# Embedding features kept as one fp32 tile: pair dot products done by single fp32 matmuls, one-hot halves summed in PSUM, and the Vector engine's residue pass and its semaphore removed

A Trainium2 kernel in raw Bass, reviewed for correctness before it was run.

## The reference

~~~python
import numpy as np
import jax
import jax.numpy as jnp
def _softmax(x, axis=-1):
    return jax.nn.softmax(x, axis=axis)
def _gelu(x):
    return jax.nn.gelu(x, approximate=True)
def _silu(x):
    return jax.nn.silu(x)
def _sigmoid(x):
    return jax.nn.sigmoid(x)
def _layernorm(x, axis=-1, eps=1e-05):
    m = jnp.mean(x, axis=axis, keepdims=True)
    v = jnp.var(x, axis=axis, keepdims=True)
    return (x - m) / jnp.sqrt(v + eps)
def _scatter_add(tgt, idx, src, axis=0):
    return tgt.at[idx].add(src)
def _segment_sum(src, seg, n):
    return jax.ops.segment_sum(src, seg, n)
kernel_name = 'mk_dlrm_tower_d1_rec_r8_786a94'
def setup_inputs(seed: int=0):
    np.random.seed(seed)
    _w = jnp.asarray
    def _rec_inputs():
        import jax
        import jax.numpy as jnp
        _tk = jax.random.key(seed)
        dense_ctx = jax.random.normal(jax.random.fold_in(_tk, 190), (2048, 16), jnp.float32)
        ids = jnp.stack([jax.random.randint(jax.random.fold_in(_tk, 200 + f), (2048,), 0, v, jnp.int32) for f, v in enumerate([12500, 12500, 125000, 12500, 1000, 1250, 1250, 12500, 1250, 12500, 1250, 1250, 12500, 1000, 1250, 12500, 1250, 12500, 1000, 1000, 1250, 1000, 1000, 1000, 1250, 1250, 1250])], axis=1)
        tbl_0 = 0.05 * jax.random.normal(jax.random.fold_in(_tk, 500 + 0), (12500, 128), jnp.float32)
        tbl_1 = 0.05 * jax.random.normal(jax.random.fold_in(_tk, 500 + 1), (12500, 128), jnp.float32)
        tbl_2 = 0.05 * jax.random.normal(jax.random.fold_in(_tk, 500 + 2), (125000, 128), jnp.float32)
        tbl_3 = 0.05 * jax.random.normal(jax.random.fold_in(_tk, 500 + 3), (12500, 128), jnp.float32)
        tbl_4 = 0.05 * jax.random.normal(jax.random.fold_in(_tk, 500 + 4), (1000, 128), jnp.float32)
        tbl_5 = 0.05 * jax.random.normal(jax.random.fold_in(_tk, 500 + 5), (1250, 128), jnp.float32)
        tbl_6 = 0.05 * jax.random.normal(jax.random.fold_in(_tk, 500 + 6), (1250, 128), jnp.float32)
        tbl_7 = 0.05 * jax.random.normal(jax.random.fold_in(_tk, 500 + 7), (12500, 128), jnp.float32)
        tbl_8 = 0.05 * jax.random.normal(jax.random.fold_in(_tk, 500 + 8), (1250, 128), jnp.float32)
        tbl_9 = 0.05 * jax.random.normal(jax.random.fold_in(_tk, 500 + 9), (12500, 128), jnp.float32)
        tbl_10 = 0.05 * jax.random.normal(jax.random.fold_in(_tk, 500 + 10), (1250, 128), jnp.float32)
        tbl_11 = 0.05 * jax.random.normal(jax.random.fold_in(_tk, 500 + 11), (1250, 128), jnp.float32)
        tbl_12 = 0.05 * jax.random.normal(jax.random.fold_in(_tk, 500 + 12), (12500, 128), jnp.float32)
        tbl_13 = 0.05 * jax.random.normal(jax.random.fold_in(_tk, 500 + 13), (1000, 128), jnp.float32)
        tbl_14 = 0.05 * jax.random.normal(jax.random.fold_in(_tk, 500 + 14), (1250, 128), jnp.float32)
        tbl_15 = 0.05 * jax.random.normal(jax.random.fold_in(_tk, 500 + 15), (12500, 128), jnp.float32)
        tbl_16 = 0.05 * jax.random.normal(jax.random.fold_in(_tk, 500 + 16), (1250, 128), jnp.float32)
        tbl_17 = 0.05 * jax.random.normal(jax.random.fold_in(_tk, 500 + 17), (12500, 128), jnp.float32)
        tbl_18 = 0.05 * jax.random.normal(jax.random.fold_in(_tk, 500 + 18), (1000, 128), jnp.float32)
        tbl_19 = 0.05 * jax.random.normal(jax.random.fold_in(_tk, 500 + 19), (1000, 128), jnp.float32)
        tbl_20 = 0.05 * jax.random.normal(jax.random.fold_in(_tk, 500 + 20), (1250, 128), jnp.float32)
        tbl_21 = 0.05 * jax.random.normal(jax.random.fold_in(_tk, 500 + 21), (1000, 128), jnp.float32)
        tbl_22 = 0.05 * jax.random.normal(jax.random.fold_in(_tk, 500 + 22), (1000, 128), jnp.float32)
        tbl_23 = 0.05 * jax.random.normal(jax.random.fold_in(_tk, 500 + 23), (1000, 128), jnp.float32)
        tbl_24 = 0.05 * jax.random.normal(jax.random.fold_in(_tk, 500 + 24), (1250, 128), jnp.float32)
        tbl_25 = 0.05 * jax.random.normal(jax.random.fold_in(_tk, 500 + 25), (1250, 128), jnp.float32)
        tbl_26 = 0.05 * jax.random.normal(jax.random.fold_in(_tk, 500 + 26), (1250, 128), jnp.float32)
        _rk = jax.random.fold_in(_tk, 7)
        W_top1 = 0.0521996 * jax.random.normal(jax.random.fold_in(_tk, 801), (367, 512), jnp.float32)
        W_top2 = 0.0441942 * jax.random.normal(jax.random.fold_in(_tk, 802), (512, 256), jnp.float32)
        W_top3 = 0.0625 * jax.random.normal(jax.random.fold_in(_tk, 803), (256, 1), jnp.float32)
        b_top1 = jnp.zeros((512,), jnp.float32)
        b_top2 = jnp.zeros((256,), jnp.float32)
        return (dense_ctx, ids, tbl_0, tbl_1, tbl_2, tbl_3, tbl_4, tbl_5, tbl_6, tbl_7, tbl_8, tbl_9, tbl_10, tbl_11, tbl_12, tbl_13, tbl_14, tbl_15, tbl_16, tbl_17, tbl_18, tbl_19, tbl_20, tbl_21, tbl_22, tbl_23, tbl_24, tbl_25, tbl_26, W_top1, b_top1, W_top2, b_top2, W_top3)
    dense_ctx, ids, tbl_0, tbl_1, tbl_2, tbl_3, tbl_4, tbl_5, tbl_6, tbl_7, tbl_8, tbl_9, tbl_10, tbl_11, tbl_12, tbl_13, tbl_14, tbl_15, tbl_16, tbl_17, tbl_18, tbl_19, tbl_20, tbl_21, tbl_22, tbl_23, tbl_24, tbl_25, tbl_26, W_top1, b_top1, W_top2, b_top2, W_top3 = _rec_inputs()
    def _L0_rec_setup():
        import jax, jax.numpy as jnp
        import numpy as np
        def _tri_indices(num_feas):
            return np.array([i * num_feas + j for j in range(1, num_feas) for i in range(j)], dtype=np.int32)
        key = jax.random.key(seed)
        batch, num_feas, embed_dim = (2048, 27, 128)
        inputs = jax.random.normal(key, (batch, num_feas, embed_dim), dtype=jnp.float32)
        return {'inputs': inputs, 'num_feas': num_feas}
    _L0_rec_all = _L0_rec_setup()
    _L0_rec_in = {k: v for k, v in _L0_rec_all.items() if k in ()}
    del _L0_rec_all
    return {'dense_ctx': dense_ctx, 'ids': ids, 'tbl_0': tbl_0, 'tbl_1': tbl_1, 'tbl_2': tbl_2, 'tbl_3': tbl_3, 'tbl_4': tbl_4, 'tbl_5': tbl_5, 'tbl_6': tbl_6, 'tbl_7': tbl_7, 'tbl_8': tbl_8, 'tbl_9': tbl_9, 'tbl_10': tbl_10, 'tbl_11': tbl_11, 'tbl_12': tbl_12, 'tbl_13': tbl_13, 'tbl_14': tbl_14, 'tbl_15': tbl_15, 'tbl_16': tbl_16, 'tbl_17': tbl_17, 'tbl_18': tbl_18, 'tbl_19': tbl_19, 'tbl_20': tbl_20, 'tbl_21': tbl_21, 'tbl_22': tbl_22, 'tbl_23': tbl_23, 'tbl_24': tbl_24, 'tbl_25': tbl_25, 'tbl_26': tbl_26, 'W_top1': W_top1, 'b_top1': b_top1, 'W_top2': W_top2, 'b_top2': b_top2, 'W_top3': W_top3}
def reference(dense_ctx, ids, tbl_0, tbl_1, tbl_2, tbl_3, tbl_4, tbl_5, tbl_6, tbl_7, tbl_8, tbl_9, tbl_10, tbl_11, tbl_12, tbl_13, tbl_14, tbl_15, tbl_16, tbl_17, tbl_18, tbl_19, tbl_20, tbl_21, tbl_22, tbl_23, tbl_24, tbl_25, tbl_26, W_top1, b_top1, W_top2, b_top2, W_top3):
    import jax
    import jax.numpy as jnp
    def _L0_rec_ref(inputs, num_feas):
        import jax, jax.numpy as jnp
        import numpy as np
        def _tri_indices(num_feas):
            return np.array([i * num_feas + j for j in range(1, num_feas) for i in range(j)], dtype=np.int32)
        dot = jnp.einsum('bnd,bmd->bnm', inputs, inputs)
        idx = jnp.asarray(_tri_indices(num_feas))
        flat = dot.reshape(inputs.shape[0], num_feas * num_feas)
        return flat[:, idx]
    e = jnp.stack([tbl_0[ids[:, 0]], tbl_1[ids[:, 1]], tbl_2[ids[:, 2]], tbl_3[ids[:, 3]], tbl_4[ids[:, 4]], tbl_5[ids[:, 5]], tbl_6[ids[:, 6]], tbl_7[ids[:, 7]], tbl_8[ids[:, 8]], tbl_9[ids[:, 9]], tbl_10[ids[:, 10]], tbl_11[ids[:, 11]], tbl_12[ids[:, 12]], tbl_13[ids[:, 13]], tbl_14[ids[:, 14]], tbl_15[ids[:, 15]], tbl_16[ids[:, 16]], tbl_17[ids[:, 17]], tbl_18[ids[:, 18]], tbl_19[ids[:, 19]], tbl_20[ids[:, 20]], tbl_21[ids[:, 21]], tbl_22[ids[:, 22]], tbl_23[ids[:, 23]], tbl_24[ids[:, 24]], tbl_25[ids[:, 25]], tbl_26[ids[:, 26]]], axis=1)
    z = _L0_rec_ref(e, 27)
    z = z.reshape(z.shape[0], -1)
    h = jnp.concatenate([z, dense_ctx], axis=1)
    h = jnp.maximum(h @ W_top1 + b_top1, 0.0)
    h = jnp.maximum(h @ W_top2 + b_top2, 0.0)
    y = h @ W_top3
    return y
_drawn_inputs = setup_inputs
def setup_inputs(seed=0):
    import zlib
    import numpy as np
    out = dict(_drawn_inputs(seed))
    spreads = {'b_top1': (0.0, 0.1), 'b_top2': (0.0, 0.1)}
    factors = {}
    for name, (base, spread) in spreads.items():
        noise = np.random.default_rng([zlib.crc32(name.encode()), seed]).standard_normal(out[name].shape)
        drawn = base * np.exp(spread * noise) if base else spread * noise
        out[name] = jnp.asarray(drawn.astype(out[name].dtype))
    for name, factor in factors.items():
        out[name] = (out[name] * factor).astype(out[name].dtype)
    return out
~~~

## The kernel before

This version passed the check below.

~~~python
from contextlib import ExitStack
import concourse.bass as bass
from concourse import mybir
P = 128
F32 = mybir.dt.float32
F32R = mybir.dt.float32r
I32 = mybir.dt.int32
ONE_HOT = (4, 13, 18, 19, 20, 21, 22, 23)
ROWS_PER_CHUNK = 125
ALU = mybir.AluOpType
ACT = mybir.ActivationFunctionType
def dlrm_tower(nc, dense, ids, idsT, tables, w1, b1, w2, b2, w3, y):
    B, FEATS = ids.shape
    D = tables[0].shape[1]
    DENSE = dense.shape[1]
    H1, H2 = w2.shape
    FLAT = w1.shape[0]
    PAIRS = FEATS * (FEATS - 1) // 2
    assert D == P and FLAT == PAIRS + DENSE
    TILE = P
    TT = 4
    BLOCK = TILE * TT
    BLOCKS = B // BLOCK
    ROWS = 32
    J = P // ROWS
    G = BLOCK // J
    GT = TILE // J
    N = FEATS - 1
    PER_BANK = 4
    GATHERED = [f for f in range(FEATS) if f not in ONE_HOT]
    GF = len(GATHERED)
    QUADS = -(-GF // PER_BANK)
    HALF = BLOCK // 2
    HT = HALF // TILE
    O = len(ONE_HOT)
    R = ROWS_PER_CHUNK
    CHUNKS = [tables[f].shape[0] // R for f in ONE_HOT]
    MAXC = max(CHUNKS)
    GROUP = 2
    GROUPS = [c // GROUP for c in CHUNKS]
    GROUP_AT = [sum(GROUPS[:o]) for o in range(O + 1)]
    GH = GROUP_AT[O]
    SLOTS = 6
    ID_SLOTS = O // 2
    O_FIRST = O // 2
    O_AHEAD = 1
    STEPS = O + HT * QUADS
    STAGES = 4
    assert all(tables[f].shape[0] == R * c and c % GROUP == 0 for f, c in zip(ONE_HOT, CHUNKS))
    assert 2 * GH % SLOTS == 0 and max(GROUPS) * O_AHEAD <= SLOTS
    UNIT = 2 * PER_BANK
    UNITS = GT // UNIT
    ZB = -(-N // PER_BANK)
    KC = -(-FLAT // P)
    C1 = H1 // P
    C2 = H2 // P
    def quad(q):
        return GATHERED[q * PER_BANK:(q + 1) * PER_BANK]
    assert all(quad(q)[-1] - quad(q)[0] == len(quad(q)) - 1 for q in range(QUADS))
    def one_hot_step(o):
        return o if o < O_FIRST else o + QUADS
    def quad_step(t, q):
        return O_FIRST + q if t == 0 else O + QUADS + q
    ctx = ExitStack()
    with ctx:
        def sb(name, shape, dt=F32):
            return ctx.enter_context(nc.sbuf_tensor(name, shape, dt))
        def ps(name, shape):
            return ctx.enter_context(nc.psum_tensor(name, shape, F32))
        def sem(name):
            return ctx.enter_context(nc.semaphore(name))
        idx = sb("idx", [P, TT, FEATS], I32)
        emb = sb("emb", [P, 2, GF, D])
        tbl_parts = sb("tbl_parts", [R, 2, sum(CHUNKS), D], F32R)
        ids_rows = sb("ids_rows", [R, ID_SLOTS, HALF], I32)
        one_hot = sb("one_hot", [R, SLOTS, GROUP, HALF], F32R)
        row_i = sb("row_i", [R, MAXC], I32)
        row_of = sb("row_of", [R, MAXC])
        embT = sb("embT", [P, 2, 2, TILE, ROWS], F32R)
        gram = sb("gram", [P, N, G])
        flatT = sb("flatT", [P, KC, BLOCK])
        h1T = sb("h1T", [P, C1, BLOCK])
        y_sb = sb("y_sb", [1, BLOCK])
        w1_sb = sb("w1_sb", [P, KC, H1])
        w2_sb = sb("w2_sb", [P, C1, H2])
        w3_sb = sb("w3_sb", [P, C2])
        b1_sb = sb("b1_sb", [P, C1])
        b2_sb = sb("b2_sb", [P, C2])
        ident = sb("ident", [P, P])
        flat = h1T[:, :, :].rearrange("p c n -> p (c n)")[:, 0:J * FLAT].rearrange("p (j k) -> p j k", j=J)
        h2T = flatT
        embT_feats = embT[:, :, :, :, :].rearrange("p t k c f -> p t k f c")
        gram_flat = gram[0:R, :, :].rearrange("p n g -> p (n g)")
        stage = [gram_flat[:, 0:MAXC * D], gram_flat[:, MAXC * D:2 * MAXC * D],
                 h1T[0:R, :, :].rearrange("p c n -> p (c n)")[:, 0:MAXC * D],
                 flatT[0:R, :, :].rearrange("p c n -> p (c n)")[:, 0:MAXC * D]]
        part_at = [sum(CHUNKS[:o]) for o in range(O)]
        embT_ps = [ps(f"embT_ps{i}", [P, 512]) for i in range(2)]
        gram_ps = [ps(f"gram_ps{i}", [P, 2, 512]) for i in range(2)]
        late_ps = [ps(f"late_ps{i}", [P, 512]) for i in range(2)]
        ident_zeroed = sem("ident_zeroed")
        ident_ready = sem("ident_ready")
        pad_zeroed = sem("pad_zeroed")
        weights_loaded = sem("weights_loaded")
        idx_loaded = [sem(f"idx_loaded{t}") for t in range(TT)]
        gathered = [[sem(f"gathered{b}_{q}") for q in range(QUADS)] for b in range(2)]
        gather_allowed = sem("gather_allowed")
        turned = sem("turned")
        rows_numbered = sem("rows_numbered")
        row_of_ready = sem("row_of_ready")
        staged = [sem(f"staged{i}") for i in range(STAGES)]
        high_ready = sem("high_ready")
        low_ready = sem("low_ready")
        ids_loaded = [sem(f"ids_loaded{i}") for i in range(ID_SLOTS)]
        one_hot_built = sem("one_hot_built")
        one_hot_used = sem("one_hot_used")
        embT_ready = sem("embT_ready")
        embT_low_ready = sem("embT_low_ready")
        dotted = sem("dotted")
        gram_ready = sem("gram_ready")
        z_turned = sem("z_turned")
        flat_ready = sem("flat_ready")
        dense_loaded = sem("dense_loaded")
        flat_turned = sem("flat_turned")
        flatT_ready = sem("flatT_ready")
        h1_summed = sem("h1_summed")
        h1_ready = sem("h1_ready")
        h2_summed = sem("h2_summed")
        h2_ready = sem("h2_ready")
        y_summed = sem("y_summed")
        y_ready = sem("y_ready")
        y_stored = sem("y_stored")
        block = ctx.enter_context(nc.Block())
        def each_block(eng, body):
            body(0)
            with eng.Fori(1, BLOCKS) as s:
                body(s)
        def first(s):
            return isinstance(s, int) and s == 0
        @block.sync
        def _(sp):
            def load_idx(s, t):
                if not first(s):
                    sp.wait_ge(turned, QUADS * (TT * (s - 1) + t + 1))
                sp.dma_start(idx[:, t, :], ids[bass.ds(s * BLOCK + t * TILE, TILE), :]).then_inc(idx_loaded[t], 16)
            def load_ids(s, half):
                for o, f in enumerate(ONE_HOT):
                    if not (first(s) and half == 0 and o < ID_SLOTS):
                        sp.wait_ge(one_hot_built, GH * (2 * s + half - (o < ID_SLOTS)) +
                                   GROUP_AT[(o - ID_SLOTS) % O + 1])
                    src = idsT[f:f + 1, bass.ds(s * BLOCK + half * HALF, HALF)].to_broadcast([R, HALF])
                    sp.dma_start(ids_rows[:, o % ID_SLOTS, :], src).then_inc(ids_loaded[o % ID_SLOTS], 16)
            def load_dense(s):
                if not first(s):
                    sp.wait_ge(h2_summed, C2 * s)
                src = dense[bass.ds(s * BLOCK, BLOCK), :].rearrange("(g j) f -> g j f", j=J)
                sp.dma_start(flat[:, :, PAIRS:FLAT], src).then_inc(dense_loaded, 16)
            load_idx(0, 0)
            load_ids(0, 0)
            for t in range(1, TT):
                load_idx(0, t)
            for k in range(KC):
                rows = min(P, FLAT - k * P)
                sp.dma_start(w1_sb[0:rows, k, :], w1[k * P:k * P + rows, :]).then_inc(weights_loaded, 16)
            sp.dma_start(w2_sb[:, :, :], w2.rearrange("(k p) n -> p k n", p=P)).then_inc(weights_loaded, 16)
            sp.dma_start(w3_sb[:, :], w3).then_inc(weights_loaded, 16)
            sp.dma_start(b1_sb[:, :], b1).then_inc(weights_loaded, 16)
            sp.dma_start(b2_sb[:, :], b2).then_inc(weights_loaded, 16)
            load_ids(0, 1)
            sp.wait_ge(low_ready, O)
            load_dense(0)
            with sp.Fori(1, BLOCKS) as s:
                for half in range(2):
                    for t in range(half * HT, (half + 1) * HT):
                        load_idx(s, t)
                    load_ids(s, half)
                load_dense(s)
        @block.gpsimd
        def _(pool):
            pool.memset(ident[:, :], 0.0).then_inc(ident_zeroed, 1)
            pool.wait_ge(ident_zeroed, 1)
            pool.affine_select(out=ident[:, :], in_=ident[:, :], compare_op=ALU.not_equal, fill=1.0, base=0,
                               pattern=[[-1, P]], channel_multiplier=1).then_inc(ident_ready, 1)
            pool.iota(row_i[:, :], pattern=[[R, MAXC]], base=0, channel_multiplier=1).then_inc(rows_numbered, 1)
            def gathers(s):
                for t in range(TT):
                    pool.wait_ge(idx_loaded[t], 16 * (s + 1))
                    for q in range(QUADS):
                        if not (first(s) and t < 2):
                            pool.wait_ge(turned, QUADS * (TT * s + t - 2) + q + 1)
                        pool.sem_inc(gather_allowed, 1)
                        for i, f in enumerate(quad(q)):
                            pool.indirect_dma_start(
                                emb[:, t % 2, q * PER_BANK + i, :], None, tables[f][:, :],
                                bass.IndirectOffsetOnAxis(ap=idx[:, t, f:f + 1], axis=0),
                            ).then_inc(gathered[t % 2][q], 16)
            each_block(pool, gathers)
        @block.tensor
        def _(pe):
            pe.wait_ge(ident_ready, 1)
            pe.wait_ge(pad_zeroed, 2)
            turned_steps = [quad_step(t, q) for t in range(HT) for q in range(QUADS)]
            def bank_free(s, half, step):
                if first(s) and half == 0 and step < 2:
                    return
                before = (step - 2) % STEPS
                behind = 2 * s + half - (step < 2)
                if before in turned_steps:
                    pe.wait_ge(embT_low_ready, HT * QUADS * behind + turned_steps.index(before) + 1)
                else:
                    pe.wait_ge(embT_ready, STEPS * behind + before + 1)
            def read_one_hot(s, half, o):
                step = one_hot_step(o)
                bank_free(s, half, step)
                if first(s) and half == 0:
                    pe.wait_ge(low_ready, o + 1)
                for i in range(GROUPS[o]):
                    k = GROUP_AT[o] + i
                    pe.wait_ge(one_hot_built, GH * (2 * s + half) + k + 1)
                    for c in range(GROUP):
                        chunk = i * GROUP + c
                        for part in range(2):
                            last = pe.matmul(embT_ps[(half * STEPS + step) % 2][:, part * HALF:(part + 1) * HALF],
                                             tbl_parts[:, part, part_at[o] + chunk, :],
                                             one_hot[:, (half * GH + k) % SLOTS, c, :],
                                             start=(chunk == 0 and part == 0), skip_group_check=True,
                                             stop=(chunk == CHUNKS[o] - 1 and part == 1))
                    last.then_inc(one_hot_used, 1)
            def turn(s, t):
                half = t // HT
                for q in range(QUADS):
                    step = quad_step(t % HT, q)
                    pe.wait_ge(gathered[t % 2][q], 16 * len(quad(q)) * (2 * s + t // 2 + 1))
                    bank_free(s, half, step)
                    for i in range(len(quad(q))):
                        last = pe.transpose(embT_ps[(half * STEPS + step) % 2][:, i * P:(i + 1) * P],
                                            emb[:, t % 2, q * PER_BANK + i, :], ident[:, :])
                    last.then_inc(turned, 1)
            def dots(s, t):
                for u in range(UNITS):
                    if not (first(s) and t == 0 and u < 2):
                        pe.wait_ge(gram_ready, UNITS * (TT * s + t) + u - 1)
                    for i in range(UNIT):
                        c = (u * UNIT + i) * J
                        high, low = (embT[:, t % 2, part, c:c + J, :] for part in range(2))
                        high_right, low_right = high[:, :, 1:FEATS], low[:, :, 1:FEATS]
                        o = gram_ps[u % 2][:, i // PER_BANK, (i % PER_BANK) * J * N:(i % PER_BANK + 1) * J * N]
                        pe.matmul(o, high, high_right, start=True, stop=False)
                        pe.matmul(o, high, low_right, start=False, stop=False)
                        last = pe.matmul(o, low, high_right, start=False, stop=True)
                    last.then_inc(dotted, 1)
            def turn_dots(s):
                pe.wait_ge(gram_ready, UNITS * TT * (s + 1))
                if not first(s):
                    pe.wait_ge(y_ready, s)
                for z in range(ZB):
                    if z >= 2:
                        pe.wait_ge(flat_ready, ZB * s + z - 1)
                    for i, n in enumerate(range(z * PER_BANK, min(N, (z + 1) * PER_BANK))):
                        last = pe.transpose(late_ps[z % 2][:, i * P:(i + 1) * P], gram[:, n, :], ident[:, :])
                    last.then_inc(z_turned, 1)
            def turn_flat(s):
                pe.wait_ge(flat_ready, ZB * (s + 1))
                pe.wait_ge(dense_loaded, 16 * (s + 1))
                for k in range(KC):
                    rows = min(P, FLAT - k * P)
                    if k >= 2:
                        pe.wait_ge(flatT_ready, KC * s + k - 1)
                    for j in range(J):
                        last = pe.transpose(late_ps[(ZB + k) % 2][0:rows, j * P:(j + 1) * P],
                                            flat[:, j, k * P:k * P + rows], ident[:, :])
                    last.then_inc(flat_turned, 1)
            def layer1(s):
                pe.wait_ge(flatT_ready, KC * (s + 1))
                for c in range(C1):
                    if c >= 2:
                        pe.wait_ge(h1_ready, C1 * s + c - 1)
                    for k in range(KC):
                        rows = min(P, FLAT - k * P)
                        last = pe.matmul(late_ps[(ZB + KC + c) % 2][:, :], w1_sb[0:rows, k, c * P:(c + 1) * P],
                                         flatT[0:rows, k, :], start=(k == 0), stop=(k == KC - 1))
                    last.then_inc(h1_summed, 1)
            def layer2(s):
                pe.wait_ge(h1_ready, C1 * (s + 1))
                for c in range(C2):
                    for k in range(C1):
                        last = pe.matmul(late_ps[(ZB + KC + C1 + c) % 2][:, :], w2_sb[:, k, c * P:(c + 1) * P],
                                         h1T[:, k, :], start=(k == 0), stop=(k == C1 - 1))
                    last.then_inc(h2_summed, 1)
            def layer3(s):
                pe.wait_ge(h2_ready, C2 * (s + 1))
                for k in range(C2):
                    last = pe.matmul(late_ps[(ZB + KC + C1 + C2) % 2][0:1, :], w3_sb[:, k:k + 1], h2T[:, k, :],
                                     start=(k == 0), stop=(k == C2 - 1))
                last.then_inc(y_summed, 1)
            def body(s):
                for half in range(2):
                    for o in range(O_FIRST):
                        read_one_hot(s, half, o)
                    if half == 0 and not first(s):
                        turn_dots(s - 1)
                    turn(s, half * HT)
                    for o in range(O_FIRST, O):
                        read_one_hot(s, half, o)
                    turn(s, half * HT + 1)
                    if not first(s):
                        if half == 0:
                            turn_flat(s - 1)
                        else:
                            layer2(s - 1)
                    pe.wait_ge(embT_ready, STEPS * (2 * s + half + 1))
                    pe.wait_ge(embT_low_ready, HT * QUADS * (2 * s + half + 1))
                    dots(s, half * HT)
                    dots(s, half * HT + 1)
                    if not first(s):
                        if half == 0:
                            layer1(s - 1)
                        else:
                            layer3(s - 1)
                if first(s):
                    pe.wait_ge(weights_loaded, 16 * (KC + 4))
            each_block(pe, body)
            turn_dots(BLOCKS - 1)
            turn_flat(BLOCKS - 1)
            layer1(BLOCKS - 1)
            layer2(BLOCKS - 1)
            layer3(BLOCKS - 1)
        @block.vector
        def _(dve):
            for b in range(2):
                dve.memset(embT[:, b, :, :, FEATS:ROWS].bitcast(F32), 0.0).then_inc(pad_zeroed, 1)
            dve.wait_ge(rows_numbered, 1)
            dve.tensor_copy(row_of[:, :], row_i[:, :]).then_inc(row_of_ready, 1)
            dve.wait_ge(row_of_ready, 1)
            def split_low(o):
                at = slice(part_at[o], part_at[o] + CHUNKS[o])
                raw = stage[o % STAGES][:, 0:CHUNKS[o] * D].rearrange("p (c d) -> p c d", d=D)
                dve.wait_ge(high_ready, o + 1)
                dve.tensor_tensor(tbl_parts[:, 1, at, :], raw, tbl_parts[:, 0, at, :].bitcast(F32),
                                  ALU.subtract).then_inc(low_ready, 1)
            def build(s, half, o):
                dve.wait_ge(ids_loaded[o % ID_SLOTS], 16 * (2 * (2 * s + half) + o // ID_SLOTS + 1))
                for i in range(GROUPS[o]):
                    k = GROUP_AT[o] + i
                    if not (first(s) and half == 0 and k < SLOTS):
                        dve.wait_ge(one_hot_used, GH * (2 * s + half) + k - SLOTS + 1)
                    for c in range(GROUP):
                        chunk = i * GROUP + c
                        last = dve.tensor_scalar(one_hot[:, (half * GH + k) % SLOTS, c, :], ids_rows[:, o % ID_SLOTS, :],
                                                 row_of[:, chunk:chunk + 1], None, ALU.is_equal)
                    last.then_inc(one_hot_built, 1)
            def turned_low(s, t):
                half = t // HT
                for q in range(QUADS):
                    step = quad_step(t % HT, q)
                    n = len(quad(q))
                    f = slice(quad(q)[0], quad(q)[0] + n)
                    dve.wait_ge(embT_ready, STEPS * (2 * s + half) + step + 1)
                    dve.tensor_tensor(
                        embT_feats[:, t % 2, 1, f, :],
                        embT_ps[(half * STEPS + step) % 2][:, 0:n * P].rearrange("p (f c) -> p f c", f=n),
                        embT_feats[:, t % 2, 0, f, :].bitcast(F32), ALU.subtract).then_inc(embT_low_ready, 1)
            def copy_dots(s):
                if not first(s):
                    dve.wait_ge(h2_summed, C2 * s)
                for z in range(ZB):
                    dve.wait_ge(z_turned, ZB * s + z + 1)
                    for i, n in enumerate(range(z * PER_BANK + 1, min(N, (z + 1) * PER_BANK) + 1)):
                        at = n * (n - 1) // 2
                        last = dve.tensor_copy(
                            flat[:, :, at:at + n],
                            late_ps[z % 2][:, i * P:(i + 1) * P].rearrange("p (j m) -> p j m", j=J)[:, :, 0:n])
                    last.then_inc(flat_ready, 1)
            def body(s):
                for half in range(2):
                    for o in range(O):
                        if first(s) and half == 0:
                            split_low(o)
                        build(s, half, o)
                        if o == O_FIRST - 1 + O_AHEAD:
                            if half == 0 and not first(s):
                                copy_dots(s - 1)
                            turned_low(s, half * HT)
                    turned_low(s, half * HT + 1)
            each_block(dve, body)
            copy_dots(BLOCKS - 1)
        @block.scalar
        def _(act):
            SPLIT_AHEAD = 2
            def load_table(o):
                f = ONE_HOT[o]
                act.dma_start(stage[o % STAGES][:, 0:CHUNKS[o] * D].rearrange("p (c d) -> p c d", d=D),
                              tables[f].rearrange("(c p) d -> p c d", p=R)).then_inc(staged[o % STAGES], 16)
            def split_high(o):
                raw = stage[o % STAGES][:, 0:CHUNKS[o] * D].rearrange("p (c d) -> p c d", d=D)
                act.wait_ge(staged[o % STAGES], 16 * (o // STAGES + 1))
                act.copy(tbl_parts[:, 0, part_at[o]:part_at[o] + CHUNKS[o], :], raw).then_inc(high_ready, 1)
            def copy_one_hot(s, half, o):
                step = one_hot_step(o)
                act.wait_ge(one_hot_used, GH * (2 * s + half) + GROUP_AT[o + 1])
                act.copy(embT_feats[:, :, :, ONE_HOT[o], :],
                         embT_ps[(half * STEPS + step) % 2][:, :].rearrange("p (k t c) -> p t k c", k=2, t=HT),
                         ).then_inc(embT_ready, 1)
            def copy_turned(s, t):
                half = t // HT
                for q in range(QUADS):
                    step = quad_step(t % HT, q)
                    n = len(quad(q))
                    act.wait_ge(turned, QUADS * (TT * s + t) + q + 1)
                    act.copy(embT_feats[:, t % 2, 0, quad(q)[0]:quad(q)[0] + n, :],
                             embT_ps[(half * STEPS + step) % 2][:, 0:n * P].rearrange("p (f c) -> p f c", f=n),
                             ).then_inc(embT_ready, 1)
            def copy_gram(s, t):
                if t == 0 and not first(s):
                    act.wait_ge(z_turned, ZB * s)
                for u in range(UNITS):
                    act.wait_ge(dotted, UNITS * (TT * s + t) + u + 1)
                    g = t * GT + u * UNIT
                    for j in range(J):
                        rows = slice(j * ROWS, (j + 1) * ROWS)
                        src = gram_ps[u % 2][rows, :, 0:PER_BANK * J * N].rearrange(
                            "p b (g j n) -> p b g j n", g=PER_BANK, j=J)[:, :, :, j, :]
                        dst = gram[rows, :, g:g + UNIT].rearrange("p n (b g) -> p b g n", b=2)
                        last = act.copy(dst, src)
                    last.then_inc(gram_ready, 1)
            def copy_flat(s):
                for k in range(KC):
                    rows = min(P, FLAT - k * P)
                    act.wait_ge(flat_turned, KC * s + k + 1)
                    act.copy(flatT[0:rows, k, :], late_ps[(ZB + k) % 2][0:rows, :]).then_inc(flatT_ready, 1)
            def relu1(s):
                for c in range(C1):
                    act.wait_ge(h1_summed, C1 * s + c + 1)
                    act.activation(h1T[:, c, :], late_ps[(ZB + KC + c) % 2][:, :], ACT.Relu,
                                   bias=b1_sb[:, c:c + 1]).then_inc(h1_ready, 1)
            def relu2(s):
                for c in range(C2):
                    act.wait_ge(h2_summed, C2 * s + c + 1)
                    act.activation(h2T[:, c, :], late_ps[(ZB + KC + C1 + c) % 2][:, :], ACT.Relu,
                                   bias=b2_sb[:, c:c + 1]).then_inc(h2_ready, 1)
            def store(s):
                act.wait_ge(y_summed, s + 1)
                if not first(s):
                    act.wait_ge(y_stored, 16 * s)
                act.copy(y_sb[0:1, :].rearrange("a (g j) -> a j g", j=J),
                         late_ps[(ZB + KC + C1 + C2) % 2][0:1, :].rearrange("a (j g) -> a j g", j=J),
                         ).then_inc(y_ready, 1)
                act.wait_ge(y_ready, s + 1)
                act.dma_start(y[bass.ds(s * BLOCK, BLOCK), :].rearrange("n a -> a n"),
                              y_sb[0:1, :]).then_inc(y_stored, 16)
            def body(s):
                for half in range(2):
                    if not (first(s) and half == 0):
                        act.wait_ge(dotted, UNITS * HT * (2 * s + half))
                    for o in range(O):
                        if first(s) and half == 0:
                            if o + SPLIT_AHEAD < O:
                                split_high(o + SPLIT_AHEAD)
                        copy_one_hot(s, half, o)
                        if first(s) and half == 0 and o + STAGES < O:
                            load_table(o + STAGES)
                        if o == O_FIRST - 1:
                            copy_turned(s, half * HT)
                    copy_turned(s, half * HT + 1)
                    if not first(s):
                        if half == 0:
                            copy_flat(s - 1)
                        else:
                            relu2(s - 1)
                    if first(s) and half == 0:
                        act.wait_ge(low_ready, O)
                    copy_gram(s, half * HT)
                    copy_gram(s, half * HT + 1)
                    if not first(s):
                        if half == 0:
                            relu1(s - 1)
                        else:
                            store(s - 1)
                if first(s):
                    act.wait_ge(weights_loaded, 16 * (KC + 4))
            for o in range(STAGES):
                load_table(o)
            for o in range(SPLIT_AHEAD):
                split_high(o)
            each_block(act, body)
            copy_flat(BLOCKS - 1)
            relu1(BLOCKS - 1)
            relu2(BLOCKS - 1)
            store(BLOCKS - 1)
            act.wait_ge(y_stored, 16 * BLOCKS)
def kernel(**inputs):
    import numpy as np
    import concourse.bacc as bacc
    from concourse.bass_utils import run_bass_kernel_spmd
    arrays = {name: np.ascontiguousarray(a) for name, a in inputs.items()}
    for name in ("b_top1", "b_top2", "W_top3"):
        arrays[name] = np.ascontiguousarray(arrays[name].reshape(-1, P).T)
    arrays["idsT"] = np.ascontiguousarray(arrays["ids"].T)
    nc = bacc.Bacc("TRN2", target_bir_lowering=False, num_devices=1)
    ap = {name: nc.dram_tensor(f"in_{name}", a.shape, mybir.dt.from_np(a.dtype), kind="ExternalInput").ap()
          for name, a in arrays.items()}
    feats = arrays["ids"].shape[1]
    y = nc.dram_tensor("out_y", (arrays["ids"].shape[0], 1), F32, kind="ExternalOutput").ap()
    dlrm_tower(nc, ap["dense_ctx"], ap["ids"], ap["idsT"], [ap[f"tbl_{f}"] for f in range(feats)], ap["W_top1"], ap["b_top1"],
               ap["W_top2"], ap["b_top2"], ap["W_top3"], y)
    r = run_bass_kernel_spmd(nc, [{f"in_{name}": a for name, a in arrays.items()}], core_ids=[0])
    return r.results[0]["out_y"]
~~~

## The change

The earlier version held every transposed embedding as a float32r high part and low part and formed each pair product with three float32r matmuls. This version keeps `embT` as one fp32 tile and forms each product with one fp32 matmul. The one-hot lookups now add table high and low parts in the same PSUM columns, so ScalarE copies out a finished fp32 value. The VectorE subtraction pass, its semaphore and half of the `embT` space go away.

~~~diff
--- before.py
+++ after.py
@@ -42,13 +42,12 @@
     GH = GROUP_AT[O]
     SLOTS = 6
     ID_SLOTS = O // 2
     O_FIRST = O // 2
-    O_AHEAD = 1
     STEPS = O + HT * QUADS
     STAGES = 4
     assert all(tables[f].shape[0] == R * c and c % GROUP == 0 for f, c in zip(ONE_HOT, CHUNKS))
-    assert 2 * GH % SLOTS == 0 and max(GROUPS) * O_AHEAD <= SLOTS
+    assert 2 * GH % SLOTS == 0
     UNIT = 2 * PER_BANK
     UNITS = GT // UNIT
     ZB = -(-N // PER_BANK)
     KC = -(-FLAT // P)
@@ -75,9 +74,9 @@
         ids_rows = sb("ids_rows", [R, ID_SLOTS, HALF], I32)
         one_hot = sb("one_hot", [R, SLOTS, GROUP, HALF], F32R)
         row_i = sb("row_i", [R, MAXC], I32)
         row_of = sb("row_of", [R, MAXC])
-        embT = sb("embT", [P, 2, 2, TILE, ROWS], F32R)
+        embT = sb("embT", [P, 2, TILE, ROWS])
         gram = sb("gram", [P, N, G])
         flatT = sb("flatT", [P, KC, BLOCK])
         h1T = sb("h1T", [P, C1, BLOCK])
         y_sb = sb("y_sb", [1, BLOCK])
@@ -88,9 +87,9 @@
         b2_sb = sb("b2_sb", [P, C2])
         ident = sb("ident", [P, P])
         flat = h1T[:, :, :].rearrange("p c n -> p (c n)")[:, 0:J * FLAT].rearrange("p (j k) -> p j k", j=J)
         h2T = flatT
-        embT_feats = embT[:, :, :, :, :].rearrange("p t k c f -> p t k f c")
+        embT_feats = embT[:, :, :, :].rearrange("p t c f -> p t f c")
         gram_flat = gram[0:R, :, :].rearrange("p n g -> p (n g)")
         stage = [gram_flat[:, 0:MAXC * D], gram_flat[:, MAXC * D:2 * MAXC * D],
                  h1T[0:R, :, :].rearrange("p c n -> p (c n)")[:, 0:MAXC * D],
                  flatT[0:R, :, :].rearrange("p c n -> p (c n)")[:, 0:MAXC * D]]
@@ -114,9 +113,8 @@
         ids_loaded = [sem(f"ids_loaded{i}") for i in range(ID_SLOTS)]
         one_hot_built = sem("one_hot_built")
         one_hot_used = sem("one_hot_used")
         embT_ready = sem("embT_ready")
-        embT_low_ready = sem("embT_low_ready")
         dotted = sem("dotted")
         gram_ready = sem("gram_ready")
         z_turned = sem("z_turned")
         flat_ready = sem("flat_ready")
@@ -198,18 +196,11 @@
         @block.tensor
         def _(pe):
             pe.wait_ge(ident_ready, 1)
             pe.wait_ge(pad_zeroed, 2)
-            turned_steps = [quad_step(t, q) for t in range(HT) for q in range(QUADS)]
             def bank_free(s, half, step):
-                if first(s) and half == 0 and step < 2:
-                    return
-                before = (step - 2) % STEPS
-                behind = 2 * s + half - (step < 2)
-                if before in turned_steps:
-                    pe.wait_ge(embT_low_ready, HT * QUADS * behind + turned_steps.index(before) + 1)
-                else:
-                    pe.wait_ge(embT_ready, STEPS * behind + before + 1)
+                if not (first(s) and half == 0 and step < 2):
+                    pe.wait_ge(embT_ready, STEPS * (2 * s + half) + step - 1)
             def read_one_hot(s, half, o):
                 step = one_hot_step(o)
                 bank_free(s, half, step)
                 if first(s) and half == 0:
@@ -219,12 +210,12 @@
                     pe.wait_ge(one_hot_built, GH * (2 * s + half) + k + 1)
                     for c in range(GROUP):
                         chunk = i * GROUP + c
                         for part in range(2):
-                            last = pe.matmul(embT_ps[(half * STEPS + step) % 2][:, part * HALF:(part + 1) * HALF],
+                            last = pe.matmul(embT_ps[(half * STEPS + step) % 2][:, 0:HALF],
                                              tbl_parts[:, part, part_at[o] + chunk, :],
                                              one_hot[:, (half * GH + k) % SLOTS, c, :],
-                                             start=(chunk == 0 and part == 0), skip_group_check=True,
+                                             start=(chunk == 0 and part == 0),
                                              stop=(chunk == CHUNKS[o] - 1 and part == 1))
                     last.then_inc(one_hot_used, 1)
             def turn(s, t):
                 half = t // HT
@@ -241,14 +232,11 @@
                     if not (first(s) and t == 0 and u < 2):
                         pe.wait_ge(gram_ready, UNITS * (TT * s + t) + u - 1)
                     for i in range(UNIT):
                         c = (u * UNIT + i) * J
-                        high, low = (embT[:, t % 2, part, c:c + J, :] for part in range(2))
-                        high_right, low_right = high[:, :, 1:FEATS], low[:, :, 1:FEATS]
                         o = gram_ps[u % 2][:, i // PER_BANK, (i % PER_BANK) * J * N:(i % PER_BANK + 1) * J * N]
-                        pe.matmul(o, high, high_right, start=True, stop=False)
-                        pe.matmul(o, high, low_right, start=False, stop=False)
-                        last = pe.matmul(o, low, high_right, start=False, stop=True)
+                        last = pe.matmul(o, embT[:, t % 2, c:c + J, :], embT[:, t % 2, c:c + J, 1:FEATS],
+                                         start=True, stop=True)
                     last.then_inc(dotted, 1)
             def turn_dots(s):
                 pe.wait_ge(gram_ready, UNITS * TT * (s + 1))
                 if not first(s):
@@ -308,9 +296,8 @@
                             turn_flat(s - 1)
                         else:
                             layer2(s - 1)
                     pe.wait_ge(embT_ready, STEPS * (2 * s + half + 1))
-                    pe.wait_ge(embT_low_ready, HT * QUADS * (2 * s + half + 1))
                     dots(s, half * HT)
                     dots(s, half * HT + 1)
                     if not first(s):
                         if half == 0:
@@ -327,9 +314,9 @@
             layer3(BLOCKS - 1)
         @block.vector
         def _(dve):
             for b in range(2):
-                dve.memset(embT[:, b, :, :, FEATS:ROWS].bitcast(F32), 0.0).then_inc(pad_zeroed, 1)
+                dve.memset(embT[:, b, :, FEATS:ROWS], 0.0).then_inc(pad_zeroed, 1)
             dve.wait_ge(rows_numbered, 1)
             dve.tensor_copy(row_of[:, :], row_i[:, :]).then_inc(row_of_ready, 1)
             dve.wait_ge(row_of_ready, 1)
             def split_low(o):
@@ -348,19 +335,8 @@
                         chunk = i * GROUP + c
                         last = dve.tensor_scalar(one_hot[:, (half * GH + k) % SLOTS, c, :], ids_rows[:, o % ID_SLOTS, :],
                                                  row_of[:, chunk:chunk + 1], None, ALU.is_equal)
                     last.then_inc(one_hot_built, 1)
-            def turned_low(s, t):
-                half = t // HT
-                for q in range(QUADS):
-                    step = quad_step(t % HT, q)
-                    n = len(quad(q))
-                    f = slice(quad(q)[0], quad(q)[0] + n)
-                    dve.wait_ge(embT_ready, STEPS * (2 * s + half) + step + 1)
-                    dve.tensor_tensor(
-                        embT_feats[:, t % 2, 1, f, :],
-                        embT_ps[(half * STEPS + step) % 2][:, 0:n * P].rearrange("p (f c) -> p f c", f=n),
-                        embT_feats[:, t % 2, 0, f, :].bitcast(F32), ALU.subtract).then_inc(embT_low_ready, 1)
             def copy_dots(s):
                 if not first(s):
                     dve.wait_ge(h2_summed, C2 * s)
                 for z in range(ZB):
@@ -376,13 +352,10 @@
                     for o in range(O):
                         if first(s) and half == 0:
                             split_low(o)
                         build(s, half, o)
-                        if o == O_FIRST - 1 + O_AHEAD:
-                            if half == 0 and not first(s):
-                                copy_dots(s - 1)
-                            turned_low(s, half * HT)
-                    turned_low(s, half * HT + 1)
+                        if half == 0 and o == O_FIRST and not first(s):
+                            copy_dots(s - 1)
             each_block(dve, body)
             copy_dots(BLOCKS - 1)
         @block.scalar
         def _(act):
@@ -397,18 +370,18 @@
                 act.copy(tbl_parts[:, 0, part_at[o]:part_at[o] + CHUNKS[o], :], raw).then_inc(high_ready, 1)
             def copy_one_hot(s, half, o):
                 step = one_hot_step(o)
                 act.wait_ge(one_hot_used, GH * (2 * s + half) + GROUP_AT[o + 1])
-                act.copy(embT_feats[:, :, :, ONE_HOT[o], :],
-                         embT_ps[(half * STEPS + step) % 2][:, :].rearrange("p (k t c) -> p t k c", k=2, t=HT),
+                act.copy(embT_feats[:, :, ONE_HOT[o], :],
+                         embT_ps[(half * STEPS + step) % 2][:, 0:HALF].rearrange("p (t c) -> p t c", t=HT),
                          ).then_inc(embT_ready, 1)
             def copy_turned(s, t):
                 half = t // HT
                 for q in range(QUADS):
                     step = quad_step(t % HT, q)
                     n = len(quad(q))
                     act.wait_ge(turned, QUADS * (TT * s + t) + q + 1)
-                    act.copy(embT_feats[:, t % 2, 0, quad(q)[0]:quad(q)[0] + n, :],
+                    act.copy(embT_feats[:, t % 2, quad(q)[0]:quad(q)[0] + n, :],
                              embT_ps[(half * STEPS + step) % 2][:, 0:n * P].rearrange("p (f c) -> p f c", f=n),
                              ).then_inc(embT_ready, 1)
             def copy_gram(s, t):
                 if t == 0 and not first(s):
~~~

## The check

The check is the build for the chip, then a run in the instruction-level simulator with its race detector on. The run must end, and the outputs must be finite and agree with the reference within bounds. The ways it can end:

A. it passes
B. a data race: two accesses to the same memory (SBUF, PSUM or DRAM) that nothing orders, a PSUM bank conflict among them
C. a semaphore race: a wait that different increments can meet, or an increment or clear that is not ordered with a wait and can change what the wait sees
D. deadlock or hang: instructions wait on each other for ever, whether the build finds the cycle, the simulator stops, or the run times out
E. NaN or inf turns up in an output or on the way
F. wrong values: finite, but they differ from the reference by more than the check allows
G. a read of memory that was never written or still holds another tile's data, or an access out of bounds
H. the build refuses the kernel: no space, an operand or instruction that the hardware rules do not allow, or a check of the builder such as low-precision accumulation
I. the chip stops the program with an error

## The review, before the run

**Constants.** There are 19 gathered features, so `QUADS` = 5, `O` = 8, `HT` = 2 and `STEPS` = 18. `GROUPS` = 4,4,4,4,5,4,4,4, so `GH` = 33. `BLOCKS` = 4, `UNITS` = 4, `ZB` = 7.

**embT_ps banks, the main risk.** PE writes them and only ScalarE reads them now. `STEPS` is even, so the bank is `step % 2` and its last use is two steps back. `bank_free` waits for `STEPS * (2 * s + half) + step - 1`, which means all steps up to `step - 2` have been copied. At half 1, step 0, it waits for 17, which covers step 16.

This needs `embT_ready` to rise in step order. ScalarE runs one-hot 0–3 (steps 0–3), quads of the first tile (4–8), one-hot 4–7 (9–12), then quads of the second tile (13–17). PE uses the same order. Every increment comes from ScalarE, so no other increment can satisfy a wait. With the VectorE reader gone, no second engine reads these banks.

**One-hot accumulation.** Both parts now target `[:, 0:HALF]`. `start` is true only for chunk 0, part 0, and `stop` only for the last chunk, part 1. No other matmul enters the bank between them. There is one open group per bank, so dropping `skip_group_check` is right. The sum is high + low plus zeros, which recovers the fp32 row to rounding. The copy reads only the 256 written columns, so columns 256–511 are never read stale.

**embT.** ScalarE writes it after `act.wait_ge(dotted, UNITS * HT * (2 * s + half))`. PE reads it after `embT_ready` reaches `STEPS * (2 * s + half + 1)`, which covers all 18 writes of the half. Pads 27–31 are zeroed for both tiles, and PE waits `pad_zeroed` 2. No feature column is unwritten: 19 quad columns plus 8 one-hot columns.

**Shapes.** `embT_feats` is `p t f c`. The one-hot destination `[P, 2, 128]` matches the source `(t c)`, and column n belongs to tile n // 128. Quad copies are `[P, n, 128]` on both sides.

**Dots.** The stationary operand has 4×32 = 128 columns and the moving operand 4×26 = 104. Four outputs fill 416 of 512 fp32 in a bank. Each is its own start/stop group, so a later `start` clears bits but not data. Both operands are F32, as in `layer1`. Precision is no worse than the three-product form, which dropped low×low.

**Ordering lost with the VectorE pass.** The deleted `embT_ready` waits might have ordered something else, so the remaining chains matter.
- Staging reuse: PE waits `low_ready` o+1 before using table o, and ScalarE waits `one_hot_used` before `load_table(o + STAGES)`.
- `gram` and `flatT` aliases of staging: ScalarE still waits `low_ready` O. `load_dense(0)` does too.
- `flat` over `h1T`: `copy_dots` waits `h2_summed`.
- `one_hot` slots: `build` still waits `one_hot_used`, and 66 % 6 = 0 keeps slot numbers steady across trips.
- `ids_rows`: SP still waits `one_hot_built`.

**Deadlock.** `copy_dots(s - 1)` still follows `build(4)`. That build covers groups 16–20 and needs at most 15 used groups. PE frees 16 in one-hot 0–3 before it enters `turn_dots`, so both sides meet. In the first half, `split_low(6)` needs `split_high(6)`, which ScalarE runs after `copy_turned(0)`. That copy depends only on PE steps 4–8. VectorE now waits on less, so no new cycle appears. The removed `O_AHEAD` assertion guarded the deleted pass; the `copy_dots` placement still meets its bound (5 ≤ 6).

**Leftovers.** No use of `O_AHEAD`, `embT_low_ready`, `turned_steps` or the fifth `embT` dimension remains. SBUF use falls by 32 KiB per partition, and PSUM stays at 8 banks.

**Least trusted place.** The rewritten `bank_free` together with the merged one-hot group; both work out above. A smaller doubt is the fp32 matmul with a three-dimensional moving operand. The same pattern was accepted as float32r, and fp32 matmuls are already used in the layers.

Chances: A 94%, B 2%, C 0.5%, D 1%, E 0.3%, F 0.7%, G 0.5%, H 0.8%, I 0.2%.

Forecast: A

## The result

The version passed the check.

## Which parts matter

Each of these was run through the same check:

- the change without its part at lines 118 to 226 (from `embT_low_ready = sem("embT_low_ready")`) of the kernel before: deadlocked ("DeadlockException: Deadlock detected! / simulate(): machine quiescent with 32 timeline(s) still parked — deadlock: /   core 0 I-1011: parked on DeviceAcquire { device: Engine { engine: PE, component: WAIT_STAGE }, role: OTHER, parts: DeviceParts { mask: 65535, mode: 0 } }")

## Why

**The bank handover and its one reader.** Each step uses bank `step % 2` of `embT_ps`. Before, a turned bank had two readers, ScalarE's copy and VectorE's subtraction, so `bank_free` waited on `embT_low_ready` for those steps.

With the subtraction gone, ScalarE is the only reader. The new wait is `pe.wait_ge(embT_ready, STEPS * (2 * s + half) + step - 1)`. After step k of a half, the count is `STEPS * (2 * s + half) + k + 1`. The previous user of the bank is step − 2, so `step - 1` is exactly the right value.

At step 0 of a later half it asks for one less than a multiple of 18, which covers step 16 of the half before. PE and ScalarE walk the steps in the same order, and ScalarE alone raises the semaphore. Asking for `step - 2` would let PE write a bank whose copy is unfinished (not run).

**The run with a part left out.** Lines 118 to 226 hold the semaphore's declaration, the body of `bank_free` and the changed lines of the one-hot matmul. With these left as before and the rest changed, the simulator deadlocked.

Reading the code gives the cause. The turned steps are 4–8 and 13–17. On PE, `read_one_hot` for o = 0 to 3 comes first, then `turn(s, t)` for the first tile. At q = 2, step 6, `before` is 4, so the old body waits for `embT_low_ready` to reach 1.

The only code that raised it was `turned_low` on VectorE, which the rest of the change deletes. PE therefore waits for an increment that no engine will issue.

The other engines stop behind PE. ScalarE, in `copy_turned`, waits for a third `turned`. VectorE waits for the 17th `one_hot_used` to build group 22, and PE has given 16. The tool message names an instruction parked on PE's `WAIT_STAGE`. That fits, but it does not name the semaphore.

**One-hot accumulation.** Both parts now add into `[:, 0:HALF]` with `start=(chunk == 0 and part == 0)`. Every other chunk adds zero to a column whose id it does not hold, so the sum is high plus low.

On a chip, if `start` had been set for both parts of chunk 0, the low part would have replaced the high part for every id below 125 (not run). Each bank holds one group at a time, so `skip_group_check` is not needed.

**The embT tile.** ScalarE rewrites it only after `act.wait_ge(dotted, UNITS * HT * (2 * s + half))`. PE reads it only after `pe.wait_ge(embT_ready, STEPS * (2 * s + half + 1))`. Nineteen gathered and eight one-hot columns fill 0–26, and the two memsets fill 27–31.

**Pair products.** Each product is one matmul with `start=True, stop=True`. Four outputs of 104 columns share a bank. A later `start` clears written-bits but leaves the finished numbers, as the Trainium skill's PSUM page states.

**VectorE's freedom.** Without its waits on `embT_ready`, `build` is still held by `one_hot_used` and `ids_loaded`. `copy_dots(s - 1)` keeps its place after build 4, which needs 15 used groups while PE has freed 16 before `turn_dots`.

**Not settled.** Only one partial run is shown. It shows that the rest of the change cannot go in with this region left as before; that the waits are the reason comes from reading the code. It does not test the accumulation flags, the tile's ordering or the numerics one by one. The margin of the numeric check is not printed.

## On a chip

The pass does not show that PE and ScalarE never meet in one PSUM bank on silicon, where the PSUM page of the Trainium skill says such a meeting raises an error and can spoil data; in `embT_ps` the code's `bank_free` wait on PE and ScalarE's waits on `one_hot_used` and `turned` are what keep them apart. Nothing shown gives the speed of the single fp32 pair matmul on a chip, or how its rounding there compares with the simulator's.

## The review in hindsight

The forecast was right. The deciding step was the count in the `embT_ps` paragraph: `step - 1` covers every copy up to step − 2, both engines follow one step order, and "Every increment comes from ScalarE". The place named least trusted, `bank_free` with the merged one-hot group, is the region whose omission deadlocked in the partial run. The leftovers check, that no use of `embT_low_ready` remains, closed that failure by reading.

Two steps were thinner than they look. "The sum is high + low plus zeros, which recovers the fp32 row to rounding" and "Precision is no worse than the three-product form" were stated without a figure for how float32r rounds; the pass is consistent with both but measures neither, and the argument rested on assumption. The deadlock paragraph says that the turned copy "depends only on PE steps 4–8", yet PE must first finish one-hot steps 0–3, which need VectorE's builds of groups 0–15. Those builds do not wait on that copy, so the conclusion stands.

## What to carry to other kernels

When a pass on one engine is deleted, search for every wait on the semaphore it raised and work out which remaining readers and writers each still has to order; the partial run, with one set of such waits left behind, deadlocked. Recompute the new threshold from the step that last used the buffer, including the wrap into the previous half. When two accumulations are merged into one PSUM region, check that only the first matmul of the merged group carries `start`.
